# Rework of accumulator evacuation, PSUM bank kinds and pool sizes in the woven fast path of a four-layer graph kernel

A Trainium2 kernel in Tile, reviewed for correctness before it was run.

## The reference

~~~python
import numpy as np
import jax
import jax.numpy as jnp
def _softmax(x, axis=-1):
    return jax.nn.softmax(x, axis=axis)
def _gelu(x):
    return jax.nn.gelu(x, approximate=True)
def _silu(x):
    return jax.nn.silu(x)
def _sigmoid(x):
    return jax.nn.sigmoid(x)
def _layernorm(x, axis=-1, eps=1e-5):
    m = jnp.mean(x, axis=axis, keepdims=True)
    v = jnp.var(x, axis=axis, keepdims=True)
    return (x - m) / jnp.sqrt(v + eps)
def _scatter_add(tgt, idx, src, axis=0):
    return tgt.at[idx].add(src)
def _segment_sum(src, seg, n):
    return jax.ops.segment_sum(src, seg, n)
kernel_name = 'mk_adj_preln_d4_adj_64_02088e'
def setup_inputs(seed: int = 0):
    np.random.seed(seed)
    _w = jnp.asarray
    def _rec_inputs():
        import jax
        import jax.numpy as jnp
        _gk = jax.random.key(seed)
        x = -9.806e-05 + 1 * jax.random.normal(jax.random.fold_in(_gk, 1), (4096, 64), jnp.float32)
        _a = jax.random.bernoulli(jax.random.fold_in(_gk, 2), 0.0078125, (4096, 4096))
        _af = _a.astype(jnp.float32)
        adj = _af
        return x, adj
    x, adj = _rec_inputs()
    def _L0_gnn_setup():
        import jax, jax.numpy as jnp
        import numpy as np
        N, D_IN, D_OUT = (8192, 64, 64)
        MAX_NEIGH = 100
        DECAY = 0.5
        key = jax.random.key(seed)
        k1, k2, k3, k4 = jax.random.split(key, 4)
        stdv = 1.0 / np.sqrt(D_OUT)
        inputs = {'input': jax.random.normal(k1, (N, D_IN), dtype=jnp.float32), 'adj': jax.random.randint(k2, (N, N), 0, 2).astype(jnp.float32), 'weight': jax.random.uniform(k3, (D_IN, D_OUT), minval=-stdv, maxval=stdv, dtype=jnp.float32), 'bias': jax.random.uniform(k4, (D_OUT,), minval=-stdv, maxval=stdv, dtype=jnp.float32)}
        return inputs
    _L0_gnn_all = _L0_gnn_setup()
    _L0_gnn_in = {k: v for k, v in _L0_gnn_all.items() if k in ('weight', 'bias', )}
    del _L0_gnn_all
    def _L1_gnn_setup():
        import jax, jax.numpy as jnp
        import numpy as np
        import math
        N = 12288
        D = 64
        SCALE0 = math.log(10.0)
        def lorentz_linear(x, W, b, scale):
            h = x @ W.T + b
            time = jax.nn.sigmoid(h[:, :1]) * jnp.exp(scale) + 1.1
            xn = h[:, 1:]
            sq = jnp.clip(jnp.sum(xn * xn, axis=-1, keepdims=True), 1e-08, None)
            s = (time * time - 1.0) / sq
            return jnp.concatenate([time, xn * jnp.sqrt(s)], axis=-1)
        key = jax.random.key(seed)
        ks = jax.random.split(key, 8)
        stdv = 1.0 / math.sqrt(D)
        x = jax.random.normal(ks[0], (N, D), dtype=jnp.float32)
        adj = (jax.random.uniform(ks[1], (N, N)) < 0.002).astype(jnp.float32)
        W = jax.random.uniform(ks[2], (D, D), minval=-stdv, maxval=stdv, dtype=jnp.float32)
        Wq = jax.random.uniform(ks[3], (D, D), minval=-stdv, maxval=stdv, dtype=jnp.float32)
        Wk = jax.random.uniform(ks[4], (D, D), minval=-stdv, maxval=stdv, dtype=jnp.float32)
        z = jnp.zeros((D,), dtype=jnp.float32)
        sc = jnp.asarray(SCALE0, dtype=jnp.float32)
        return {'x': x, 'adj': adj, 'W': W, 'b': z, 'scale': sc, 'Wq': Wq, 'bq': z, 'scale_q': sc, 'Wk': Wk, 'bk': z, 'scale_k': sc, 'att_bias': jnp.asarray(20.0, dtype=jnp.float32), 'att_scale': jnp.asarray(math.sqrt(D), dtype=jnp.float32)}
    _L1_gnn_all = _L1_gnn_setup()
    _L1_gnn_in = {k: v for k, v in _L1_gnn_all.items() if k in ('W', 'b', 'scale', 'Wq', 'bq', 'scale_q', 'Wk', 'bk', 'scale_k', 'att_bias', 'att_scale', )}
    del _L1_gnn_all
    def _L2_gnn_setup():
        import jax, jax.numpy as jnp
        import numpy as np
        N, D = (12288, 64)
        def _ggc(x, adj, W, wih, whh, bih, bhh):
            m = adj @ (x @ W)
            gi = m @ wih.T + bih
            gh = x @ whh.T + bhh
            i_r, i_z, i_n = jnp.split(gi, 3, axis=-1)
            h_r, h_z, h_n = jnp.split(gh, 3, axis=-1)
            r = jax.nn.sigmoid(i_r + h_r)
            z = jax.nn.sigmoid(i_z + h_z)
            n = jnp.tanh(i_n + r * h_n)
            return (1.0 - z) * n + z * x
        key = jax.random.key(seed)
        ks = jax.random.split(key, 8)
        s = 1.0 / np.sqrt(D)
        return {'x': jax.random.normal(ks[0], (N, D), jnp.float32), 'adj': jax.random.uniform(ks[1], (N, N), jnp.float32), 'W1': jax.random.normal(ks[2], (D, D), jnp.float32) * s, 'wih1': jax.random.normal(ks[3], (3 * D, D), jnp.float32) * s, 'whh1': jax.random.normal(ks[4], (3 * D, D), jnp.float32) * s, 'bih1': jnp.zeros((3 * D,), jnp.float32), 'bhh1': jnp.zeros((3 * D,), jnp.float32), 'W2': jax.random.normal(ks[5], (D, D), jnp.float32) * s, 'wih2': jax.random.normal(ks[6], (3 * D, D), jnp.float32) * s, 'whh2': jax.random.normal(ks[7], (3 * D, D), jnp.float32) * s, 'bih2': jnp.zeros((3 * D,), jnp.float32), 'bhh2': jnp.zeros((3 * D,), jnp.float32)}
    _L2_gnn_all = _L2_gnn_setup()
    _L2_gnn_in = {k: v for k, v in _L2_gnn_all.items() if k in ('W1', 'wih1', 'whh1', 'bih1', 'bhh1', 'W2', 'wih2', 'whh2', 'bih2', 'bhh2', )}
    del _L2_gnn_all
    def _L3_gnn_setup():
        import jax, jax.numpy as jnp
        import numpy as np
        EPS = 1e-15
        TANH_CLAMP = 15.0
        ARTANH_BOUND = 1.0 - 1e-05
        DEN_EPS = 1e-10
        def _norm(x):
            return jnp.maximum(jnp.linalg.norm(x, axis=-1, keepdims=True), EPS)
        def _artanh(x):
            return jnp.arctanh(jnp.clip(x, -ARTANH_BOUND, ARTANH_BOUND))
        def _tanh(x):
            return jnp.tanh(jnp.clip(x, -TANH_CLAMP, TANH_CLAMP))
        def mobius_matvec(W, x):
            x_norm = _norm(x)
            mx = x @ W
            mx_norm = _norm(mx)
            res = _tanh(mx_norm / x_norm * _artanh(x_norm)) * (mx / mx_norm)
            zero = jnp.all(mx == 0.0, axis=-1, keepdims=True)
            return jnp.where(zero, 0.0, res)
        def mobius_scalar_mul(r, x):
            x_norm = _norm(x)
            return _tanh(r * _artanh(x_norm)) * (x / x_norm)
        def lambda_x(x):
            return 2.0 / jnp.maximum(1.0 - jnp.sum(x * x, axis=-1, keepdims=True), EPS)
        def weighted_midpoint_lincomb(A, X):
            gamma = lambda_x(X)
            num = A @ (gamma * X)
            den = A @ (gamma - 1.0)
            sgn = jnp.where(den >= 0.0, 1.0, -1.0)
            den = sgn * jnp.maximum(jnp.abs(den), DEN_EPS)
            two_mean = num / den
            mid = mobius_scalar_mul(0.5, two_mean)
            alpha = jnp.sum(A, axis=1, keepdims=True)
            return mobius_scalar_mul(alpha, mid)
        def expmap0(u):
            un = _norm(u)
            return _tanh(un) * (u / un)
        def logmap0(y):
            yn = _norm(y)
            return _artanh(yn) * (y / yn)
        key = jax.random.key(seed)
        k1, k2, k3 = jax.random.split(key, 3)
        n, d_in, d_out = (10000, 64, 64)
        X = jax.random.normal(k1, (n, d_in), jnp.float32)
        X = 0.7 * X / (1.0 + jnp.linalg.norm(X, axis=-1, keepdims=True))
        A_hat = jax.random.uniform(k2, (n, n), jnp.float32) / n
        W = jax.random.normal(k3, (d_in, d_out), jnp.float32) * 0.01
        return {'X': X, 'A_hat': A_hat, 'W': W}
    _L3_gnn_all = _L3_gnn_setup()
    _L3_gnn_in = {k: v for k, v in _L3_gnn_all.items() if k in ('W', )}
    del _L3_gnn_all
    return {
        "x": x,
        "adj": adj,
        "L0_gnn_weight": _L0_gnn_in["weight"],
        "L0_gnn_bias": _L0_gnn_in["bias"],
        "L1_gnn_W": _L1_gnn_in["W"],
        "L1_gnn_b": _L1_gnn_in["b"],
        "L1_gnn_scale": _L1_gnn_in["scale"],
        "L1_gnn_Wq": _L1_gnn_in["Wq"],
        "L1_gnn_bq": _L1_gnn_in["bq"],
        "L1_gnn_scale_q": _L1_gnn_in["scale_q"],
        "L1_gnn_Wk": _L1_gnn_in["Wk"],
        "L1_gnn_bk": _L1_gnn_in["bk"],
        "L1_gnn_scale_k": _L1_gnn_in["scale_k"],
        "L1_gnn_att_bias": _L1_gnn_in["att_bias"],
        "L1_gnn_att_scale": _L1_gnn_in["att_scale"],
        "L2_gnn_W1": _L2_gnn_in["W1"],
        "L2_gnn_wih1": _L2_gnn_in["wih1"],
        "L2_gnn_whh1": _L2_gnn_in["whh1"],
        "L2_gnn_bih1": _L2_gnn_in["bih1"],
        "L2_gnn_bhh1": _L2_gnn_in["bhh1"],
        "L2_gnn_W2": _L2_gnn_in["W2"],
        "L2_gnn_wih2": _L2_gnn_in["wih2"],
        "L2_gnn_whh2": _L2_gnn_in["whh2"],
        "L2_gnn_bih2": _L2_gnn_in["bih2"],
        "L2_gnn_bhh2": _L2_gnn_in["bhh2"],
        "L3_gnn_W": _L3_gnn_in["W"],
    }
def reference(x, adj, L0_gnn_weight, L0_gnn_bias, L1_gnn_W, L1_gnn_b, L1_gnn_scale, L1_gnn_Wq, L1_gnn_bq, L1_gnn_scale_q, L1_gnn_Wk, L1_gnn_bk, L1_gnn_scale_k, L1_gnn_att_bias, L1_gnn_att_scale, L2_gnn_W1, L2_gnn_wih1, L2_gnn_whh1, L2_gnn_bih1, L2_gnn_bhh1, L2_gnn_W2, L2_gnn_wih2, L2_gnn_whh2, L2_gnn_bih2, L2_gnn_bhh2, L3_gnn_W):
    import jax
    import jax.numpy as jnp
    def _L0_gnn_ref(input, adj, weight, bias):
        import jax, jax.numpy as jnp
        import numpy as np
        N, D_IN, D_OUT = (8192, 64, 64)
        MAX_NEIGH = 100
        DECAY = 0.5
        support = input @ weight
        mask = (adj != 0).astype(support.dtype)
        rank = jnp.cumsum(mask, axis=1)
        deg = rank[:, -1:]
        k = jnp.minimum(deg, float(MAX_NEIGH))
        pos = rank - (deg - k)
        w = mask * jnp.where(pos > 0, DECAY ** (k - pos), 0.0)
        out = w @ support + bias
        return out
    def _L1_gnn_ref(x, adj, W, b, scale, Wq, bq, scale_q, Wk, bk, scale_k, att_bias, att_scale):
        import jax, jax.numpy as jnp
        import numpy as np
        import math
        N = 12288
        D = 64
        SCALE0 = math.log(10.0)
        def lorentz_linear(x, W, b, scale):
            h = x @ W.T + b
            time = jax.nn.sigmoid(h[:, :1]) * jnp.exp(scale) + 1.1
            xn = h[:, 1:]
            sq = jnp.clip(jnp.sum(xn * xn, axis=-1, keepdims=True), 1e-08, None)
            s = (time * time - 1.0) / sq
            return jnp.concatenate([time, xn * jnp.sqrt(s)], axis=-1)
        h = lorentz_linear(x, W, b, scale)
        q = lorentz_linear(h, Wq, bq, scale_q)
        k = lorentz_linear(h, Wk, bk, scale_k)
        qm = jnp.concatenate([-q[:, :1], q[:, 1:]], axis=-1)
        att = 2.0 + 2.0 * (qm @ k.T)
        att = jax.nn.sigmoid(att / att_scale + att_bias)
        att = adj * att
        support = att @ h
        inner = -support[:, :1] ** 2 + jnp.sum(support[:, 1:] ** 2, axis=-1, keepdims=True)
        denorm = jnp.sqrt(jnp.clip(jnp.abs(-inner), 1e-08, None))
        return support / denorm
    def _L2_gnn_ref(x, adj, W1, wih1, whh1, bih1, bhh1, W2, wih2, whh2, bih2, bhh2):
        import jax, jax.numpy as jnp
        import numpy as np
        N, D = (12288, 64)
        def _ggc(x, adj, W, wih, whh, bih, bhh):
            m = adj @ (x @ W)
            gi = m @ wih.T + bih
            gh = x @ whh.T + bhh
            i_r, i_z, i_n = jnp.split(gi, 3, axis=-1)
            h_r, h_z, h_n = jnp.split(gh, 3, axis=-1)
            r = jax.nn.sigmoid(i_r + h_r)
            z = jax.nn.sigmoid(i_z + h_z)
            n = jnp.tanh(i_n + r * h_n)
            return (1.0 - z) * n + z * x
        h = jax.nn.relu(_ggc(x, adj, W1, wih1, whh1, bih1, bhh1))
        return jax.nn.relu(_ggc(h, adj, W2, wih2, whh2, bih2, bhh2))
    def _L3_gnn_ref(X, A_hat, W):
        import jax, jax.numpy as jnp
        import numpy as np
        EPS = 1e-15
        TANH_CLAMP = 15.0
        ARTANH_BOUND = 1.0 - 1e-05
        DEN_EPS = 1e-10
        def _norm(x):
            return jnp.maximum(jnp.linalg.norm(x, axis=-1, keepdims=True), EPS)
        def _artanh(x):
            return jnp.arctanh(jnp.clip(x, -ARTANH_BOUND, ARTANH_BOUND))
        def _tanh(x):
            return jnp.tanh(jnp.clip(x, -TANH_CLAMP, TANH_CLAMP))
        def mobius_matvec(W, x):
            x_norm = _norm(x)
            mx = x @ W
            mx_norm = _norm(mx)
            res = _tanh(mx_norm / x_norm * _artanh(x_norm)) * (mx / mx_norm)
            zero = jnp.all(mx == 0.0, axis=-1, keepdims=True)
            return jnp.where(zero, 0.0, res)
        def mobius_scalar_mul(r, x):
            x_norm = _norm(x)
            return _tanh(r * _artanh(x_norm)) * (x / x_norm)
        def lambda_x(x):
            return 2.0 / jnp.maximum(1.0 - jnp.sum(x * x, axis=-1, keepdims=True), EPS)
        def weighted_midpoint_lincomb(A, X):
            gamma = lambda_x(X)
            num = A @ (gamma * X)
            den = A @ (gamma - 1.0)
            sgn = jnp.where(den >= 0.0, 1.0, -1.0)
            den = sgn * jnp.maximum(jnp.abs(den), DEN_EPS)
            two_mean = num / den
            mid = mobius_scalar_mul(0.5, two_mean)
            alpha = jnp.sum(A, axis=1, keepdims=True)
            return mobius_scalar_mul(alpha, mid)
        def expmap0(u):
            un = _norm(u)
            return _tanh(un) * (u / un)
        def logmap0(y):
            yn = _norm(y)
            return _artanh(yn) * (y / yn)
        XW = mobius_matvec(W, X)
        AXW = weighted_midpoint_lincomb(A_hat, XW)
        return expmap0(jax.nn.relu(logmap0(AXW)))
    h = jnp.maximum(_layernorm(x, axis=-1), 0.0)
    x = x + _L0_gnn_ref(h, adj, L0_gnn_weight, L0_gnn_bias)
    h = jnp.maximum(_layernorm(x, axis=-1), 0.0)
    x = x + _L1_gnn_ref(h, adj, L1_gnn_W, L1_gnn_b, L1_gnn_scale, L1_gnn_Wq, L1_gnn_bq, L1_gnn_scale_q, L1_gnn_Wk, L1_gnn_bk, L1_gnn_scale_k, L1_gnn_att_bias, L1_gnn_att_scale)
    h = jnp.maximum(_layernorm(x, axis=-1), 0.0)
    x = x + _L2_gnn_ref(h, adj, L2_gnn_W1, L2_gnn_wih1, L2_gnn_whh1, L2_gnn_bih1, L2_gnn_bhh1, L2_gnn_W2, L2_gnn_wih2, L2_gnn_whh2, L2_gnn_bih2, L2_gnn_bhh2)
    h = jnp.maximum(_layernorm(x, axis=-1), 0.0)
    x = x + _L3_gnn_ref(h, adj, L3_gnn_W)
    return x
~~~

## The kernel before

This version deadlocked:

~~~text
DeadlockException: Deadlock detected!
Tile ps_l_4775 (needed by I-4776, InstMatmult from kernel.py::607) is waiting for a slot of tag 'two' of pool 'fps' (bufs=2); all of that tag's slots are held by ih_4748, rz_4747.
Tile stage_4826 (needed by I-4827, InstDMACopy from kernel.py::980) is waiting for a slot of tag 'b4' of pool 'fb4' (bufs=4); all of that tag's slots are held by stage_4738, stage_4756, stage_4799, stage_4813.
If the tiles on a line above must be live at the same time, raise bufs= for their tag or give some of them another tag.
  line 1232, in kernel: with tile.TileContext(nc) as tc:
~~~

Parts that the change does not touch are left out, as marked.

~~~python
import math
from contextlib import ExitStack
import concourse.bass as bass
import concourse.tile as tile
from concourse import mybir
from concourse.masks import make_identity
from concourse._compat import with_exitstack
F32 = mybir.dt.float32
BF16 = mybir.dt.bfloat16
I32 = mybir.dt.int32
AF = mybir.ActivationFunctionType
ALU = mybir.AluOpType
AX = mybir.AxisListType
I16 = mybir.dt.int16
F8 = mybir.dt.float8e4
P = 128
D = 64
NH = 2
CW = 512
MAX_NEIGH = 100.0
OFF = 200.0
E23 = float(2 ** 23)
LN_EPS = 1e-5
NORM_EPS2 = 1e-30
ARTANH_BOUND = 1.0 - 1e-05
TANH_CLAMP = 15.0
DEN_EPS = 1e-10
ARTANH_MAX = math.atanh(0.9999899864196777)
W3 = 3 * (D + 1) + 1
@with_exitstack
def general_kernel(ctx: ExitStack, tc: tile.TileContext, t: dict, out: bass.AP):
    nc = tc.nc
    adjT = t["adjT"]
    N = adjT.shape[0]
    NB = N // P
    HB = NB // NH
    HN = N // NH
    NCH = HN // CW
    const = ctx.enter_context(tc.tile_pool(name="const", bufs=1))
    keep = ctx.enter_context(tc.tile_pool(name="keep", bufs=1))
    adjp = ctx.enter_context(tc.tile_pool(name="adj", bufs=2))
    edge = ctx.enter_context(tc.tile_pool(name="edge", bufs=2))
    feat = ctx.enter_context(tc.tile_pool(name="feat", bufs=2))
    nm = ctx.enter_context(tc.tile_pool(name="nm", bufs=5))
    small = ctx.enter_context(tc.tile_pool(name="small", bufs=16))
    accp = ctx.enter_context(tc.tile_pool(name="acc", bufs=1, space=bass.MemoryType.PSUM))
    wkp = ctx.enter_context(tc.tile_pool(name="wk", bufs=2, space=bass.MemoryType.PSUM))
    def bcast(ap, shape):
        return ap.to_broadcast(shape)
    def load(name, shape, src):
        w = const.tile(shape, F32, name=name)
        nc.scalar.dma_start(w, src)
        return w
    def load_aug(name, w_src, b_src):
        w = const.tile([D + 1, w_src.shape[1]], F32, name=name)
# ... lines 56 to 62 left out
    X = []
    x_nm = t["x"].rearrange("(b p) d -> p b d", p=P)
    for h in range(NH):
        xh = keep.tile([P, HB, D], F32, name=f"X{h}")
        nc.sync.dma_start(xh, x_nm[:, h * HB:(h + 1) * HB, :])
        X.append(xh)
    ident = const.tile([P, P], F32, name="ident")
# ... lines 70 to 88 left out
    att_mul = const.tile([P, 1], F32, name="att_mul")
    nc.vector.reciprocal(att_mul, att_scale)
    nc.vector.tensor_scalar(att_mul, att_mul, 2.0, None, op0=ALU.mult)
    att_add = const.tile([P, 1], F32, name="att_add")
    nc.vector.tensor_tensor(att_add, att_mul, att_bias, ALU.add)
    diff = const.tile([P, P], F32, name="diff")
    nc.gpsimd.iota(diff, pattern=[[-1, P]], base=0, channel_multiplier=1,
                   allow_small_or_imprecise_dtypes=True)
    after = const.tile([P, P], F32, name="after")
    nc.vector.tensor_scalar(after, diff, 0.0, None, op0=ALU.is_gt)
    tri = const.tile([P, P], BF16, name="tri")
    nc.vector.scalar_tensor_tensor(tri, ident, -OFF, after, op0=ALU.mult, op1=ALU.add)
    ones = const.tile([P, P], BF16, name="ones")
    nc.vector.memset(ones, 1.0)
    exp_bias = const.tile([P, 1], F32, name="exp_bias")
    nc.vector.memset(exp_bias, (127.0 - OFF) * E23)
    def nm_tile(name="nm", **kw):
        return nm.tile([P, HB, D], F32, tag=kw.pop("tag", "nm"), name=name, **kw)
    def stat(name="st"):
        return small.tile([P, HB], F32, tag="st", name=name)
# ... lines 109 to 134 left out
    def to_fm(src, dst):
        for g in range(HB // 8):
            ps = wkp.tile([P, 1024], F32, tag="wk", name="ps_t")
# ... lines 138 to 141 left out
    def to_pairs(src, dst):
        for g in range(src.shape[1] // 8):
            ps = wkp.tile([P, 1024], F32, tag="wk", name="ps_t")
# ... lines 145 to 148 left out
    def fm_tile(name="fm", **kw):
        return feat.tile([D + 1, HN], F32, tag=kw.pop("tag", "fm"), name=name, **kw)
    def linear(fm, w, k):
        ps = wkp.tile([P, HB, D], F32, tag="wk", name="ps_l")
# ... lines 153 to 155 left out
    def to_nm(src, rows_in, slot, use):
        per = 1024 // slot
        for g in range(HB // per):
            ps = wkp.tile([P, per, slot], F32, tag="wk", name="ps_n")
# ... lines 160 to 164 left out
    def aggregate(m, lhs, weigh, descending, evac, post):
        pairs = list(range(NB // 2))[::-1] if descending else list(range(NB // 2))
        packed = m == D
        for h in range(NH):
            n_acc = NCH // 2 if packed else NCH
            banks = [accp.tile([P, CW], F32, tag=f"acc{c}", name=f"acc{c}") for c in range(n_acc)]
# ... lines 171 to 182 left out
            for i, pair in enumerate(pairs):
                a = adjp.tile([P, 2, HN], F32, tag="a", name="a")
# ... lines 185 to 199 left out
    def evac_copy(m):
        def evac(h, accs):
            agg[h] = feat.tile([D + 2, HN], F32, tag="agg", name="agg", bufs=2)
# ... lines 203 to 211 left out
    S = {}
    def s_tile(layer, h, w=D):
        s = keep.tile([P, HB, D + 2], F32, tag="S", name=f"S{layer}_{h}", bufs=4)
# ... lines 215 to 225 left out
    def weigh0(h, i, pair, s, a):
        if i == 0 and s == 0:
            later[h] = edge.tile([P, HN], BF16, tag="later", name="later", bufs=1)
        ws = {}
        cols = slice(s * 1024, (s + 1) * 1024)
        for j in (1, 0):
            first = i == 0 and j == 1
            mask = edge.tile([P, 1024], BF16, tag="mask", name="mask", bufs=3)
            nc.vector.tensor_scalar(mask, a[:, j, cols], 0.0, None, op0=ALU.not_equal)
            ps = wkp.tile([P, 1024], F32, tag="wk", name="cnt")
# ... lines 236 to 245 left out
            e = edge.tile([P, 1024], F32, tag="e1", name="expo")
            nc.scalar.activation(e, ps, AF.Identity, bias=exp_bias, scale=-E23)
            ws[j] = edge.tile([P, 1024], I32, tag="e2", name="w", bufs=4)
# ... lines 249 to 251 left out
    def evac0(h, accs):
        agg[h] = feat.tile([D + 2, HN], F32, tag="agg", name="agg", bufs=2)
        for c in range(NCH):
            nc.scalar.activation(agg[h][:D, c * CW:(c + 1) * CW], accs[c], AF.Identity, bias=b0)
    def post0(h):
        def add(g, n, ps):
            nc.vector.tensor_tensor(X[h][:, g:g + n, :], X[h][:, g:g + n, :], ps, ALU.add)
        to_nm(agg[h], D, D, add)
        pre1(h)
    qT, kT = {}, {}
    def lorentz(fm, w, es, dst, negate_time):
        hs = nm_tile("hs")
        nc.scalar.activation(hs, linear(fm, w, D + 1), AF.Copy)
# ... lines 265 to 276 left out
    def pre1(h):
# ... lines 278 to 287 left out
        kT[h] = feat.tile([P, HN // 2], F32, tag="kT", name="kT", bufs=2)
# ... lines 289 to 291 left out
        qT[h] = feat.tile([P, HN], F32, tag="qT", name="qT", bufs=2)
        for g in range(HB // 8):
            ps = wkp.tile([P, 1024], F32, tag="wk", name="ps_t")
# ... lines 295 to 299 left out
    def weigh1(h, i, pair, s, a):
        kb = kT[pair // (HB // 2)][:, (pair % (HB // 2)) * P:(pair % (HB // 2) + 1) * P]
        ws = {}
        for c in (2 * s, 2 * s + 1):
            cols = slice(c * CW, (c + 1) * CW)
            ps = wkp.tile([P, 2, CW], F32, tag="wk", name="score")
# ... lines 306 to 308 left out
            g = edge.tile([P, 2, CW], F32, tag="e1", name="sig")
            nc.scalar.activation(g, ps, AF.Sigmoid, bias=att_add, scale=att_mul)
            w = edge.tile([P, 2, CW], F32, tag="e2", name="att", bufs=4)
            nc.vector.tensor_tensor(w, g, a[:, :, cols], ALU.mult)
            ws[c] = w
        return lambda j, c: ws[c][:, j, :]
    def post1(h):
        sup = nm_tile("sup")
        def take(g, n, ps):
# ... lines 318 to 329 left out
    G, GT = {}, {}
    def source2(h, step, g, gT):
        G[step, h], GT[step, h] = g, gT
        to_fm(g, gT)
# ... lines 334 to 338 left out
    def gates(h, step, dst):
        _, wih, whh = ggc_w[step]
        mT, xT, x = agg[h], GT[step, h], G[step, h]
        for g in range(HB // 4):
            ps = wkp.tile([P, 4, 4 * D], F32, tag="wk", name="gate")
# ... lines 344 to 350 left out
            rz = feat.tile([P, 4, 2 * D], F32, tag="rz", name="rz", bufs=2)
            nc.scalar.activation(rz, ps[:, :, :2 * D], AF.Sigmoid)
            n = feat.tile([P, 4, D], F32, tag="cand", name="cand", bufs=2)
# ... lines 354 to 356 left out
            d = feat.tile([P, 4, D], F32, tag="upd", name="upd", bufs=2)
# ... lines 358 to 360 left out
            nc.vector.tensor_scalar(dst[:, g * 4:g * 4 + 4, :], d, 0.0, None, op0=ALU.max)
    def post2a(h):
        g = nm_tile("g1", tag="g1", bufs=2)
        gates(h, 0, g)
        source2(h, 1, g, fm_tile("g1T", tag="kT", bufs=2))
    def post2b(h):
        o = nm_tile("o2")
        gates(h, 1, o)
# ... lines 369 to 375 left out
    def artanh(x):
# ... lines 377 to 391 left out
        low = small.tile([P, HB], I32, tag="low", name="low", bufs=2)
# ... lines 393 to 399 left out
    def rescale(v, length, n):
        nc.vector.tensor_tensor(length, length, recip(n), ALU.mult)
        nc.vector.tensor_tensor(v, v, rows(length), ALU.mult)
    def pre3(h):
        hn = nm_tile("h3")
        relu_ln(X[h], hn)
# ... lines 406 to 455 left out
    for h in range(NH):
        pre0(h)
    aggregate(D, lhs_of(0), weigh0, True, evac0, post0)
    aggregate(D, lhs_of(1), weigh1, False, evac_copy(D), post1)
    aggregate(D, lhs_of(2), plain, False, evac_copy(D), post2a)
    aggregate(D, lhs_of(3), plain, False, evac_copy(D), post2b)
    aggregate(D + 2, lhs_of(4), plain, False, evac_copy(D + 2), post3)
NQ = 4
QB = 8
CB = 4
W0 = float(2.0 ** 27)
class Layout:
    def __init__(self):
        self.n = 0
        self.at = {}
        for name, width in (("w0", 2 * D), ("w1", 2 * D), ("wkq", 4 * D), ("gw1", 2 * D), ("gw2", 2 * D),
                            ("w3", 2 * D), ("b1", D), ("bkq", 2 * D), ("b0", 1), ("gb1", 6), ("gb2", 6),
                            ("scales", 5), ("g1", 8 * D), ("g2", 8 * D)):
            self.at[name] = slice(self.n, self.n + width)
            self.n += width
class Weave:
# ... lines 477 to 485 left out
    def draw(self, n=1):
        for _ in range(n):
            for work in self.work[:self.width]:
                if next(work, self) is self:
                    self.work.remove(work)
    def until(self, key, ready):
        while key not in ready:
            self.draw()
    def finish(self):
        while self.work:
            self.draw()
@with_exitstack
def fast_kernel(ctx: ExitStack, tc: tile.TileContext, t: dict, out: bass.AP, flag: bass.AP):
    nc = tc.nc
    adjT = t["adjT"]
    N = adjT.shape[0]
    NB = N // P
    L = Layout()
    const = ctx.enter_context(tc.tile_pool(name="fconst", bufs=1))
    b1p = ctx.enter_context(tc.tile_pool(name="fb1", bufs=8))
    b2p = ctx.enter_context(tc.tile_pool(name="fb2", bufs=23))
    b4p = ctx.enter_context(tc.tile_pool(name="fb4", bufs=4))
    small = ctx.enter_context(tc.tile_pool(name="fsmall", bufs=48))
    psp = ctx.enter_context(tc.tile_pool(name="fps", bufs=1, space=bass.MemoryType.PSUM))
    dram = ctx.enter_context(tc.tile_pool(name="fdram", bufs=1, space=bass.MemoryType.DRAM))
    def one(name):
        return psp.tile([P, CW], F32, tag="one", name=name, bufs=4)
    def two(name):
        return psp.tile([P, 2 * CW], F32, tag="two", name=name, bufs=2)
    def bank(kind, name):
        return one(name) if kind == 1 else two(name)[:, :CW]
    def b2(name, shape=(P, QB, D), dtype=F32):
        return b2p.tile(list(shape), dtype, tag="b2", name=name)
    def stat(name, n):
        return small.tile([P, 2 * QB], F32, tag="st", name=name)[:, :n]
    V, S_, G_ = nc.vector, nc.scalar, nc.gpsimd
    ctx.enter_context(tc.manual_schedule())
    weave = Weave()
    W = const.tile([P, L.at["scales"].stop], F32, name="W")
    x_nm = t["x"].rearrange("(b p) d -> p b d", p=P)
    xq = {}
    def load_x(q):
        xq[q] = b2(f"x{q}")
        nc.scalar.dma_start(xq[q], x_nm[:, q * QB:(q + 1) * QB, :])
    load_x(NQ - 1)
    S_.dma_start(W, t["consts"][:, :L.at["scales"].stop])
    for q in range(NQ - 1)[::-1]:
        load_x(q)
    def w(name, a=0, b=None):
        s = L.at[name]
        return W[:, s.start + a:s.stop if b is None else s.start + b]
    ident = const.tile([P, P], F32, name="fident")
    make_identity(nc, ident)
# ... lines 539 to 542 left out
    tri = const.tile([P, P], BF16, name="ftri")
    V.scalar_tensor_tensor(tri, ident, -MAX_NEIGH, after, op0=ALU.mult, op1=ALU.add)
    upd = const.tile([P, P], BF16, name="fupd")
    V.tensor_scalar(upd, tri, -1.0, 1.0, op0=ALU.mult, op1=ALU.add)
    both = const.tile([P, D], F32, name="both")
    V.tensor_tensor(both, ident[:, :D], ident[:, D:], ALU.add)
    es = const.tile([P, 3], F32, name="es")
    S_.activation(es, w("scales", 0, 3), AF.Exp)
    att_mul = const.tile([P, 1], F32, name="fatt_mul")
    V.reciprocal(att_mul, w("scales", 4, 5))
    V.tensor_scalar(att_mul, att_mul, 2.0, None, op0=ALU.mult)
    att_add = const.tile([P, 1], F32, name="fatt_add")
    V.tensor_tensor(att_add, att_mul, w("scales", 3, 4), ALU.add)
    gate_b = const.tile([P, 4], F32, name="gate_b")
    for i in (1, 2):
        V.tensor_tensor(gate_b[:, 2 * i - 2:2 * i], w(f"gb{i}", 0, 2), w(f"gb{i}", 3, 5), ALU.add)
    A8 = [[const.tile([P, 2, 2 * CW], F8, name=f"A{q}_{i}") for i in range(NB // 2)] for q in range(NQ)]
    def rows(s, width=D):
        return s[:, :, None].to_broadcast([P, s.shape[1], width])
    def squares(v, nb=QB):
        sq = b2("sq")[:, :nb, :v.shape[2]]
        S_.activation(sq, v, AF.Square)
        yield from hop("AD")
        s = stat("ss", nb)
        V.tensor_reduce(s, sq, AX.X, ALU.add)
# ... lines 568 to 572 left out
    def rsqrt(v, eng):
        n = v.shape[1]
        guess = small.tile([P, 2 * QB], I32, tag="st", name="guess")[:, :n]
# ... lines 576 to 591 left out
    def relu_ln(x, dst):
# ... lines 593 to 603 left out
        V.scalar_tensor_tensor(dst, xc, 0.0, rows(r), op0=ALU.max, op1=ALU.mult)
    hop = weave.hop
    def mm(o, lhsT, rhs, start=True, stop=True):
        nc.tensor.matmul(o, lhsT, rhs, start=start, stop=stop, skip_group_check=True)
    def like(o, rhs):
        return o if len(rhs.shape) == 2 else o.rearrange("p (j n) -> p j n", n=rhs.shape[2])
    def transpose4(src, kind, dst):
        yield from hop("DP")
        ps = bank(kind, "ps_t")
        for j in range(4):
            nc.tensor.transpose(ps[:, j * P:(j + 1) * P], src[:, 2 * j:2 * j + 2, :].rearrange("p t d -> p (t d)"), ident)
        yield from hop("PA")
        S_.activation(dst, ps, AF.Copy)
    def linear4(fm, weights, kind):
        yield from hop("AP")
        ps = bank(kind, "ps_l")
        for j in range(4):
            mm(ps[:, j * P:(j + 1) * P], fm[:, j * P:(j + 1) * P], weights)
        yield from hop("PD")
        return ps
    def flat(v):
        return v.rearrange("p b d -> p (b d)")
    def split3(ps, scale, hm, lo):
        S_.activation(hm[:, :, :D], ps, AF.Copy, scale=scale)
        r = b2("rest")
        yield from hop("AD")
        V.scalar_tensor_tensor(r, ps, scale, hm[:, :, :D], op0=ALU.mult, op1=ALU.subtract)
        yield from hop("DA")
        S_.activation(hm[:, :, D:], r, AF.Copy)
        yield from hop("AD")
        V.tensor_tensor(lo, r, hm[:, :, D:], ALU.subtract)
    HM, LO = {}, {}
    DONE = set()
    def parts(layer, q):
        HM[layer, q] = b2(f"hm{layer}_{q}", (P, QB, 2 * D), BF16)
        LO[layer, q] = b1p.tile([P, QB, D], BF16, tag="b1", name=f"lo{layer}_{q}")
        return HM[layer, q], LO[layer, q]
    def blocks(v):
        return v.rearrange("p (b d) -> p b d", d=D)
    def add_hm(acc, layer, b, c, rhs, first):
        o = like(acc[c], rhs)
        mm(o, HM[layer, b // QB][:, b % QB, :], rhs, start=first, stop=False)
    def add_lo(acc, layer, b, c, rhs, last):
        o = like(acc[c], rhs)[c * D:(c + 1) * D]
        mm(o, LO[layer, b // QB][:, b % QB, :], rhs, start=False, stop=last)
    def evac(acc, bias=None):
        a = [b2(f"agg{c}", (P, CW)) for c in (0, 1)]
        if bias is None:
            S_.activation(a[0], acc[0], AF.Copy)
            V.tensor_copy(a[1], acc[1])
        else:
            S_.activation(a[0], acc[0], AF.Identity, bias=bias)
            V.tensor_scalar(a[1], acc[1], bias, None, op0=ALU.add)
        yield from hop("AP")
        return a
    def to_nm(a, kind):
        ps = bank(kind, "ps_n")
        for b in range(QB):
            mm(ps[:, b * D:(b + 1) * D], a[b // CB][:, (b % CB) * P:(b % CB + 1) * P], both)
            if b == 3:
                yield from hop("DP")
            elif b % 2:
                yield
        return blocks(ps)
    def pre0(q):
        h = b2("h0")
        yield from relu_ln(xq[q], h)
        fm = b2("h0T", (P, CW))
        yield from transpose4(h, 1, fm)
        yield from split3(blocks((yield from linear4(fm, w("w0"), 1))), W0, *parts(0, q))
    tiles = [(q, b) for q in range(NQ) for b in range(NB)[::-1]]
    loaded = {}
    def load0(n):
        if n < len(tiles):
            q, b = tiles[n]
            loaded[n] = b4p.tile([P, 2 * CW], F32, tag="b4", name="stage")
            nc.sync.dma_start(loaded[n], adjT[b * P:(b + 1) * P, q * 2 * CW:(q + 1) * 2 * CW])
    def stream0(q):
        cnt = [two(f"cnt{c}")[:, :CW] for c in (0, 1)]
        acc = [one(f"acc{c}") for c in (0, 1)]
        cols = [slice(c * CW, (c + 1) * CW) for c in (0, 1)]
        def turn(b):
            n = q * NB + NB - 1 - b
            a = A8[q][b // 2][:, b % 2, :]
            G_.tensor_copy(a, loaded.pop(n), saturate=False)
            load0(n + 4)
            wt = b2("w", (P, 2 * CW), I16)
            for c in (0, 1):
# ... lines 692 to 695 left out
                if c == 0:
                    S_.activation(wt[:, cols[c]], cnt[c], AF.Relu, scale=-128.0)
                else:
                    V.tensor_scalar(wt[:, cols[c]], cnt[c], -128.0, 0.0, op0=ALU.mult, op1=ALU.max)
            return [wt[:, x].bitcast(BF16) for x in cols]
# ... lines 701 to 710 left out
        for b in range(1, NB, 2)[::-1]:
            w0 = turn(b)
            weave.draw()
            if behind:
                add_first(*behind)
            weave.draw()
            w1 = turn(b - 1)
            weave.draw()
            if behind:
                add_second(*behind)
            weave.draw()
            behind = (b, w0, w1)
        add_first(*behind)
        add_second(*behind)
        return acc
    x_spill = {}
    q_spill = {}
    def post0(q, acc):
        X = b2(f"x{q}")
        nc.scalar.dma_start(X, x_nm[:, q * QB:(q + 1) * QB, :])
        a = yield from evac(acc, w("b0"))
        ps = yield from to_nm(a, 1)
        yield from hop("PD")
        V.tensor_tensor(X, X, ps, ALU.add)
        yield from pre1(q, X)
    S1, kT = {}, {}
    def lorentz(hs, e):
        n = len(hs) * QB
        tm, ss = stat("tm", n), stat("ss", n)
        for i, h in enumerate(hs):
            part = slice(i * QB, (i + 1) * QB)
            sq = b2("sq")[:, :, :D - 1]
            S_.activation(sq, h[:, :, 1:], AF.Square)
            S_.activation(tm[:, part], h[:, :, 0], AF.Sigmoid)
            yield from hop("AD")
            V.tensor_reduce(ss[:, part], sq, AX.X, ALU.add)
            V.tensor_scalar(tm[:, part], tm[:, part], e[i], 1.1, op0=ALU.mult, op1=ALU.add)
# ... lines 748 to 763 left out
    def pre1(q, X):
        h = b2("h1")
        yield from relu_ln(X, h)
        x_spill[q] = dram.tile([P, QB * D], F32, name=f"xs{q}")
        nc.sync.dma_start(x_spill[q], flat(X))
        fm = b2("h1T", (P, CW))
        yield from transpose4(h, 1, fm)
        hs = b2("hs")
        ps = yield from linear4(fm, w("w1"), 1)
        V.tensor_tensor(hs, blocks(ps), w("b1")[:, None, :].to_broadcast([P, QB, D]), ALU.add)
        yield from hop("DA")
        every = slice(0, QB)
        S1[q] = b2(f"S1_{q}")
        tm, f = yield from lorentz([hs], [es[:, 0:1]])
        yield from stretch(hs, tm, f, S1[q][:, :, None, :], every, 1.0)
        fm = b2("hlT", (P, CW))
        yield from transpose4(S1[q], 1, fm)
        hk, hq = b2("hk"), b2("hq")
        yield from hop("AP")
        for g in range(2):
            ps = one("ps_kq")
            for j in range(2):
                mm(ps[:, j * 2 * P:(j + 1) * 2 * P], fm[:, (2 * g + j) * P:(2 * g + j + 1) * P], w("wkq"))
            yield from hop("PD")
            v = ps.rearrange("p (b t d) -> p b t d", t=2, d=D)
# ... lines 789 to 796 left out
        for c in range(2):
            yield from stretch(hq, tm[:, QB:], f[:, QB:], ys[c], slice(c * CB, (c + 1) * CB), -1.0)
        kT[q] = b2(f"kT{q}", (P, CW))
        yield from transpose4(y, 1, kT[q])
        for c in range(2):
            qd = b2("qd", (P, CW))
            yield from transpose4(ys[c].rearrange("p b t d -> p (b t) d"), 1, qd)
            q_spill[q, c] = dram.tile([P, CW], F32, name=f"qs{q}_{c}")
            nc.scalar.dma_start(q_spill[q, c], qd)
    qd = {}
    def load1(q):
        if q < NQ:
            qd[q] = [b2("qd", (P, CW)) for _ in range(2)]
            for c in range(2):
                nc.sync.dma_start(qd[q][c], q_spill[q, c])
    def stream1(q):
        acc = [one(f"acc{c}") for c in (0, 1)]
        def weigh(i, c):
            kb = kT[i // 4][:, (i % 4) * P:(i % 4 + 1) * P]
            ps = two("score").rearrange("p (j n) -> p j n", j=2)
            for j in range(2):
                half = slice(j * D, (j + 1) * D)
                mm(ps[:, j, :], kb[half, :], qd[q][c][half, :])
            g = b4p.tile([P, 2, CW], F32, tag="b4", name="sig")
# ... lines 821 to 829 left out
        for i in range(NB // 2):
            if i == NB // 2 - 4:
                weave.finish()
            gs = []
            for c in (0, 1):
                gs.append(weigh(i, c))
                weave.draw(2 if q == 0 else 1)
            for c in (0, 1):
                if behind:
                    add(c, *behind)
                weave.draw(2 if q == 0 else 1)
            behind = (i, gs)
            if i == 8:
                load1(q + 1)
        for c in (0, 1):
            add(c, *behind)
        return acc
    X = {}
    def post1(q, acc, kind):
        X[q] = b2(f"X{q}")
        nc.sync.dma_start(flat(X[q]), x_spill[q])
        sup = b2("sup")
        a = yield from evac(acc)
        ps = yield from to_nm(a, kind)
        yield from hop("PA")
        sq = b2("sq")
        S_.activation(sq, ps, AF.Square)
        S_.activation(sup, ps, AF.Copy)
        yield from hop("AD")
        s = stat("space", QB)
        V.tensor_reduce(s, sq[:, :, 1:], AX.X, ALU.add)
        V.tensor_tensor(s, s, sq[:, :, 0], ALU.subtract)
        a = stat("abs", QB)
        V.tensor_scalar(a, s, -1.0, 1e-8, op0=ALU.mult, op1=ALU.max)
        V.tensor_tensor(s, s, a, ALU.max)
# ... lines 865 to 873 left out
        gT = b2("gT", (P, CW))
        yield from transpose4(g, kind, gT)
        yield from source2(q, 0, gT, kind)
    g_spill = {}
    def source2(q, step, gT, kind):
        g_spill[step, q] = dram.tile([P, CW], F32, name=f"gs{step}_{q}")
        nc.scalar.dma_start(g_spill[step, q], gT)
        ps = yield from linear4(gT, w(f"gw{step + 1}"), kind)
        yield from split3(blocks(ps), 1.0, *parts(2 + step, q))
        yield from hop("DP")
        DONE.add((2 + step, q))
    def a8(q, b):
        v = A8[q][b // 2][:, b % 2, :].rearrange("p (j c n) -> p c j n", c=2, n=P)
        return lambda c: v[:, c]
    state = {}
    def load2(step, q):
        lo, hi = slice(0, D), slice(D, P)
        mx = [b2(f"mx{c}", (P, CW)) for c in (0, 1)]
        xT = b2("xT", (P, CW))
        g = g_spill[step, q]
        nc.sync.dma_start(mx[0][lo, :], g[lo, :])
        nc.sync.dma_start(mx[1][hi, :], g[hi, :])
        nc.sync.dma_start(xT, g)
        state[step, q] = mx, xT
    def sum2(acc, layer, q, bs, checks=0):
        for i, b in enumerate(bs):
            for c in (0, 1):
                add_hm(acc, layer, b, c, a8(q, b)(c), b == 0)
            weave.draw()
            if i % 3 == 0 and checks > i // 3:
                check(1)
        for b in bs:
            for c in (0, 1):
                add_lo(acc, layer, b, c, a8(q, b)(c), b == NB - 1)
            if b % 2:
                weave.draw()
    def layer2(step, post):
        layer = 2 + step
        pieces = [range(k * QB, (k + 1) * QB) for k in range(NQ)]
        accs = {}
        for k, bs in enumerate(pieces[:-1]):
            weave.until((layer, k), DONE)
            for q in (0, 1):
                if k == 0:
                    accs[q] = [one(f"acc{c}") for c in (0, 1)]
                sum2(accs[q], layer, q, bs)
        weave.until((layer, NQ - 1), DONE)
        for q in range(NQ):
            load2(step, q)
            if q > 1:
                accs[q] = [one(f"acc{c}") for c in (0, 1)]
            for bs in pieces[-1:] if q < 2 else pieces:
                sum2(accs[q], layer, q, bs, 3)
            weave.add(post(q, accs.pop(q)))
    def gates(q, step, acc):
        lo, hi = slice(0, D), slice(D, P)
        mx, xT = state.pop((step, q))
        mt = b2("mt", (P, CW))
        for c, (own, other) in enumerate(((lo, hi), (hi, lo))):
            S_.activation(mt[other, :], acc[c][own, :], AF.Copy)
        yield from hop("AD")
        for c, (own, other) in enumerate(((lo, hi), (hi, lo))):
            V.tensor_tensor(mx[c][other, :], acc[c][other, :], mt[other, :], ALU.add)
        yield from hop("DP")
        gw, gb = gate_w[step], w(f"gb{step + 1}")
        rz, ih = two("rz"), two("ih")
        for i, o in enumerate((rz[:, :CW], rz[:, CW:], ih[:, CW:], ih[:, :CW])):
            for c in (0, 1):
                k = (4 * c + i) * D
                mm(o[lo if c == 0 else hi, :], gw[:, k:k + D], mx[c])
            yield
        yield from hop("PA")
        r, z = b2("r", (P, CW)), b2("z", (P, CW))
        S_.activation(r, rz[:, :CW], AF.Sigmoid, bias=gate_b[:, 2 * step:2 * step + 1])
        S_.activation(z, rz[:, CW:], AF.Sigmoid, bias=gate_b[:, 2 * step + 1:2 * step + 2])
        yield from hop("AD")
        V.scalar_tensor_tensor(r, ih[:, CW:], gb[:, 5:6], r, op0=ALU.add, op1=ALU.mult)
        V.tensor_tensor(r, r, ih[:, :CW], ALU.add)
        yield from hop("DA")
        S_.activation(r, r, AF.Tanh, bias=gb[:, 2:3])
        yield from hop("AD")
        V.tensor_tensor(xT, xT, r, ALU.subtract)
        V.tensor_tensor(xT, xT, z, ALU.mult)
        V.tensor_tensor(xT, xT, r, ALU.add)
        yield from hop("DA")
        S_.activation(xT, xT, AF.Relu)
        return xT
    def post2a(q, acc):
        x = yield from gates(q, 0, acc)
        yield from source2(q, 1, x, 2)
    def post2b(q, acc):
        o = yield from gates(q, 1, acc)
        yield from hop("AP")
        ps = two("ps_o")[:, :CW]
        for j in range(4):
            nc.tensor.transpose(ps[:, j * P:(j + 1) * P], o[:, j * P:(j + 1) * P], ident)
        yield from hop("PD")
        V.tensor_tensor(X[q], X[q], blocks(ps), ALU.add)
        yield from pre3(q)
    odd = const.tile([P, NQ * NB], F32, name="odd")
    todo = [(b, q) for b in range(NB) for q in range(NQ)]
    checked = []
    def load_check():
        if todo:
            b, q = todo.pop(0)
            stage = b4p.tile([P, 2 * CW], F32, tag="b4", name="stage")
            nc.sync.dma_start(stage, adjT[b * P:(b + 1) * P, q * 2 * CW:(q + 1) * 2 * CW])
            checked.append((stage, q * NB + b))
    def check(n):
        while n and (todo or checked):
            while todo and len(checked) < 3:
                load_check()
            stage, i = checked.pop(0)
            V.scalar_tensor_tensor(stage, stage, 0.0, stage, op0=ALU.not_equal, op1=ALU.not_equal,
                                   accum_out=odd[:, i:i + 1])
# ... lines 989 to 998 left out
    def artanh(x, nb=QB):
# ... lines 1000 to 1006 left out
        S_.activation(q, q, AF.Ln)
        yield from hop("AD")
        x2 = stat("x2", nb)
        V.tensor_tensor(x2, xc, xc, ALU.mult)
        p = stat("po", nb)
        V.tensor_scalar(p, x2, 1.0 / 13, None, op0=ALU.mult)
        for k in (11, 9, 7, 5, 3):
            V.scalar_tensor_tensor(p, p, 1.0 / k, x2, op0=ALU.add, op1=ALU.mult)
        V.scalar_tensor_tensor(p, p, 1.0, xc, op0=ALU.add, op1=ALU.mult)
        V.tensor_scalar(q, q, 0.5, None, op0=ALU.mult)
        low = small.tile([P, 2 * QB], I32, tag="st", name="flow")[:, :nb]
        V.tensor_scalar(low, xc, 0.25, None, op0=ALU.is_lt)
        V.copy_predicated(q, low, p)
        return q
    S3 = {}
    def pre3(q):
        hn = b2("h3")
        yield from relu_ln(X[q], hn)
        fm = b2("h3T", (P, CW))
        yield from transpose4(hn, 2, fm)
        ps = yield from linear4(fm, w("w3"), 2)
        mx = b2("mxn")
        S_.activation(mx, blocks(ps), AF.Copy)
        xn, xr = yield from norm(hn)
        mn, mr = yield from norm(mx)
        a = yield from artanh(xn)
        V.tensor_tensor(a, a, mn, ALU.mult)
        V.tensor_tensor(a, a, xr, ALU.mult)
        V.tensor_scalar(a, a, TANH_CLAMP, None, op0=ALU.min)
        yield from hop("DA")
        S_.activation(a, a, AF.Tanh)
        yield from hop("AD")
        g = stat("gam", QB)
        V.tensor_tensor(g, a, a, ALU.mult)
# ... lines 1041 to 1046 left out
        for c in range(2):
            half = slice(c * CB, (c + 1) * CB)
            v = b2("s3v", (P, CB, D + 1))
            V.tensor_tensor(v[:, :, :D], mx[:, half, :], rows(a[:, half]), ALU.mult)
            V.tensor_scalar(v[:, :, D], g[:, half], -1.0, None, op0=ALU.add)
            s = S3[q, c] = b2(f"S3_{q}_{c}", (P, CB, W3), BF16)
            e = D + 1
            yield from hop("DA")
            S_.activation(s[:, :, :e], v, AF.Copy)
            yield from hop("AD")
            V.tensor_tensor(v, v, s[:, :, :e], ALU.subtract)
            yield from hop("DA")
            S_.activation(s[:, :, e:2 * e], v, AF.Copy)
            yield from hop("AD")
            V.tensor_tensor(s[:, :, 2 * e:3 * e], v, s[:, :, e:2 * e], ALU.subtract)
            G_.memset(s[:, :, 3 * e:], 1.0)
        yield from hop("DP")
        DONE.add((4, q))
    out_nm = out.rearrange("(b p) d -> p b d", p=P)
    dst = {}
    def sum3(u, lo, hi):
        if u not in dst:
            if (u // 2) % 2 == 0:
                v = [one("acc3") for _ in range(2)]
            else:
                v = two("acc3")
                v = [v[:, :CW], v[:, CW:]]
            dst[u] = [x.rearrange("p (k n) -> p k n", k=2) for x in v]
        for d in range(CB):
            o = dst[u][d // 2][:, d % 2, :W3]
            cols = slice((u % 2) * CW + d * P, (u % 2) * CW + (d + 1) * P)
            for b in range(lo, hi):
                mm(o, A8[u // 2][b // 2][:, b % 2, cols], S3[b // QB, b % QB // CB][:, b % CB, :],
                   start=b == 0 and d % 2 == 0, stop=b == NB - 1)
                if b % 4 == 3:
                    weave.draw()
    def layer3():
        late = NB - QB
        first = (0, 1, 2)
        for k in range(NQ - 1):
            weave.until((4, k), DONE)
            for u in first:
                sum3(u, k * QB, k * QB + QB)
        weave.until((4, NQ - 1), DONE)
        for u in range(2 * NQ):
            sum3(u, late if u in first else 0, NB)
            weave.add(post3(u, dst.pop(u)))
            check(6)
    def post3(u, banks):
        e = D + 1
        v = b2("num")[:, :CB, :]
        den, alpha = stat("den", CB), stat("alpha", CB)
        n65 = b2("n65", (P, CB, e))
        for k in range(2):
            o, ps = n65[:, 2 * k:2 * k + 2, :], banks[k]
            S_.activation(o, ps[:, :, :e], AF.Copy)
            V.tensor_copy(alpha[:, 2 * k:2 * k + 2], ps[:, :, 3 * e])
            yield from hop("AD")
            V.tensor_tensor(o, o, ps[:, :, e:2 * e], ALU.add)
            V.tensor_tensor(o, o, ps[:, :, 2 * e:3 * e], ALU.add)
# ... lines 1107 to 1127 left out
        S_.activation(th, th, AF.Tanh)
        yield from hop("AD")
        V.tensor_tensor(th, th, nr, ALU.mult)
        V.tensor_tensor(v, v, rows(th), ALU.mult)
        x = X[u // 2][:, (u % 2) * CB:(u % 2 + 1) * CB, :]
        V.tensor_tensor(x, x, v, ALU.add)
        nc.sync.dma_start(out_nm[:, u * CB:(u + 1) * CB, :], x)
    for n in range(4):
        load0(n)
    weave.add(pre0(NQ - 1))
    weave.finish()
    for q in range(NQ - 1)[::-1]:
        weave.add(pre0(q))
    weave.room = dict(DA=1, DP=2, AP=2, AD=1, DG=1, GD=3)
    for q in range(NQ):
        weave.add(post0(q, stream0(q)))
    load1(0)
    weave.room = dict(DA=3, DP=4, AP=2, AD=1, DG=3, GD=3)
    for q in range(NQ):
        weave.add(post1(q, stream1(q), 1 if q < NQ - 1 else 2))
    weave.room = dict(DA=2, DP=3, AP=2, AD=2, PA=2, PD=2, DG=2, GD=5)
    weave.width = 2
    gate_w = []
    for step in range(2):
        gate_w.append(b2(f"g{step}", (P, 8 * D)))
        nc.sync.dma_start(gate_w[step], t["consts"][:, L.at[f"g{step + 1}"]])
        layer2(step, post2b if step else post2a)
    layer3()
    weave.finish()
    check(len(todo) + len(checked))
    total = stat("total", 1)
    V.tensor_reduce(total, odd, AX.X, ALU.add)
    flag_ps = one("flag_ps")
    ones = const.tile([P, 1], F32, name="fones")
# ... lines 1162 to 1164 left out
def pack_consts(given):
    import numpy as np
    L = Layout()
# ... lines 1168 to 1177 left out
    diag("wkq", np.concatenate([given("L1_gnn_Wk").T, given("L1_gnn_Wq").T], 1))
    diag("w3", given("L3_gnn_W"))
    put("b1", np.broadcast_to(given("L1_gnn_b"), (P, D)))
    put("bkq", np.broadcast_to(np.concatenate([given("L1_gnn_bk"), given("L1_gnn_bq")]), (P, 2 * D)))
    put("b0", given("L0_gnn_bias").reshape(D, 1))
    for i, name in enumerate(("scale", "scale_q", "scale_k", "att_bias", "att_scale")):
        put("scales", np.broadcast_to(given("L1_gnn_" + name).reshape(1, 1), (P, 1)), 0, i)
    for i in (1, 2):
        diag(f"gw{i}", given(f"L2_gnn_W{i}"))
        ih, hh = given(f"L2_gnn_wih{i}").T, given(f"L2_gnn_whh{i}").T
        for par in range(2):
            x, m = (0, D) if par == 0 else (D, 0)
            for g, (wm, wx) in enumerate(((0, 0), (1, 1), (None, 2), (2, None))):
                col = (4 * par + g) * D
# ... lines 1192 to 1200 left out
def kernel(**inputs):
# ... lines 1202 to 1227 left out
    for name, a in host.items():
        arrays[f"in_{name}"] = np.ascontiguousarray(a)
        aps[name] = nc.dram_tensor(f"in_{name}", a.shape, mybir.dt.from_np(a.dtype), kind="ExternalInput").ap()
    out = nc.dram_tensor("out_x", host["x"].shape, F32, kind="ExternalOutput").ap()
    with tile.TileContext(nc) as tc:
        with tc.tile_pool(name="flag", bufs=1) as flagp:
            flag = flagp.tile([1, 1], I32, name="flag")
# ... lines 1235 to 1241 left out
~~~

## The change

The fast path weaves per-quarter epilogues as Python generators between the big adjacency matmul streams, under a manual schedule. In layers 0 to 2 this version empties each stream's PSUM accumulators at once, through `evac` called inline and a new `take2`, so an epilogue there no longer holds accumulator banks while it waits its turn. Epilogues that can overlap another quarter's gates, `post2b(2)` excepted, move to the single-bank tag, and layer 3 delays its first two-bank accumulator until the last gates are done. One more 2 KiB work slot is paid for by halving the small statistics pool.

~~~diff
--- before.py
+++ after.py
@@ -502,11 +502,11 @@
     NB = N // P
     L = Layout()
     const = ctx.enter_context(tc.tile_pool(name="fconst", bufs=1))
     b1p = ctx.enter_context(tc.tile_pool(name="fb1", bufs=8))
-    b2p = ctx.enter_context(tc.tile_pool(name="fb2", bufs=23))
+    b2p = ctx.enter_context(tc.tile_pool(name="fb2", bufs=24))
     b4p = ctx.enter_context(tc.tile_pool(name="fb4", bufs=4))
-    small = ctx.enter_context(tc.tile_pool(name="fsmall", bufs=48))
+    small = ctx.enter_context(tc.tile_pool(name="fsmall", bufs=24))
     psp = ctx.enter_context(tc.tile_pool(name="fps", bufs=1, space=bass.MemoryType.PSUM))
     dram = ctx.enter_context(tc.tile_pool(name="fdram", bufs=1, space=bass.MemoryType.DRAM))
     def one(name):
         return psp.tile([P, CW], F32, tag="one", name=name, bufs=4)
@@ -653,11 +653,11 @@
             V.tensor_copy(a[1], acc[1])
         else:
             S_.activation(a[0], acc[0], AF.Identity, bias=bias)
             V.tensor_scalar(a[1], acc[1], bias, None, op0=ALU.add)
-        yield from hop("AP")
         return a
     def to_nm(a, kind):
+        yield from hop("AP")
         ps = bank(kind, "ps_n")
         for b in range(QB):
             mm(ps[:, b * D:(b + 1) * D], a[b // CB][:, (b % CB) * P:(b % CB + 1) * P], both)
             if b == 3:
@@ -724,12 +724,11 @@
         add_second(*behind)
         return acc
     x_spill = {}
     q_spill = {}
-    def post0(q, acc):
+    def post0(q, a):
         X = b2(f"x{q}")
         nc.scalar.dma_start(X, x_nm[:, q * QB:(q + 1) * QB, :])
-        a = yield from evac(acc, w("b0"))
         ps = yield from to_nm(a, 1)
         yield from hop("PD")
         V.tensor_tensor(X, X, ps, ALU.add)
         yield from pre1(q, X)
@@ -844,13 +843,12 @@
         for c in (0, 1):
             add(c, *behind)
         return acc
     X = {}
-    def post1(q, acc, kind):
+    def post1(q, a, kind):
         X[q] = b2(f"X{q}")
         nc.sync.dma_start(flat(X[q]), x_spill[q])
         sup = b2("sup")
-        a = yield from evac(acc)
         ps = yield from to_nm(a, kind)
         yield from hop("PA")
         sq = b2("sq")
         S_.activation(sq, ps, AF.Square)
@@ -923,18 +921,21 @@
             if q > 1:
                 accs[q] = [one(f"acc{c}") for c in (0, 1)]
             for bs in pieces[-1:] if q < 2 else pieces:
                 sum2(accs[q], layer, q, bs, 3)
-            weave.add(post(q, accs.pop(q)))
-    def gates(q, step, acc):
+            take2(q, step, accs.pop(q))
+            weave.add(post(q))
+    def take2(q, step, acc):
         lo, hi = slice(0, D), slice(D, P)
-        mx, xT = state.pop((step, q))
+        mx = state[step, q][0]
         mt = b2("mt", (P, CW))
         for c, (own, other) in enumerate(((lo, hi), (hi, lo))):
             S_.activation(mt[other, :], acc[c][own, :], AF.Copy)
-        yield from hop("AD")
         for c, (own, other) in enumerate(((lo, hi), (hi, lo))):
             V.tensor_tensor(mx[c][other, :], acc[c][other, :], mt[other, :], ALU.add)
+    def gates(q, step):
+        lo, hi = slice(0, D), slice(D, P)
+        mx, xT = state.pop((step, q))
         yield from hop("DP")
         gw, gb = gate_w[step], w(f"gb{step + 1}")
         rz, ih = two("rz"), two("ih")
         for i, o in enumerate((rz[:, :CW], rz[:, CW:], ih[:, CW:], ih[:, :CW])):
@@ -957,20 +958,22 @@
         V.tensor_tensor(xT, xT, r, ALU.add)
         yield from hop("DA")
         S_.activation(xT, xT, AF.Relu)
         return xT
-    def post2a(q, acc):
-        x = yield from gates(q, 0, acc)
-        yield from source2(q, 1, x, 2)
-    def post2b(q, acc):
-        o = yield from gates(q, 1, acc)
+    def post2a(q):
+        x = yield from gates(q, 0)
+        yield from source2(q, 1, x, 1 if q < NQ - 1 else 2)
+    def post2b(q):
+        o = yield from gates(q, 1)
         yield from hop("AP")
-        ps = two("ps_o")[:, :CW]
+        DONE.add(("gates", q))
+        kind = 1 if q < NQ - 2 else 2
+        ps = bank(kind, "ps_o")
         for j in range(4):
             nc.tensor.transpose(ps[:, j * P:(j + 1) * P], o[:, j * P:(j + 1) * P], ident)
         yield from hop("PD")
         V.tensor_tensor(X[q], X[q], blocks(ps), ALU.add)
-        yield from pre3(q)
+        yield from pre3(q, kind)
     odd = const.tile([P, NQ * NB], F32, name="odd")
     todo = [(b, q) for b in range(NB) for q in range(NQ)]
     checked = []
     def load_check():
@@ -1018,14 +1021,14 @@
         V.tensor_scalar(low, xc, 0.25, None, op0=ALU.is_lt)
         V.copy_predicated(q, low, p)
         return q
     S3 = {}
-    def pre3(q):
+    def pre3(q, kind):
         hn = b2("h3")
         yield from relu_ln(X[q], hn)
         fm = b2("h3T", (P, CW))
-        yield from transpose4(hn, 2, fm)
-        ps = yield from linear4(fm, w("w3"), 2)
+        yield from transpose4(hn, kind, fm)
+        ps = yield from linear4(fm, w("w3"), kind)
         mx = b2("mxn")
         S_.activation(mx, blocks(ps), AF.Copy)
         xn, xr = yield from norm(hn)
         mn, mr = yield from norm(mx)
@@ -1082,12 +1085,14 @@
                     weave.draw()
     def layer3():
         late = NB - QB
         first = (0, 1, 2)
-        for k in range(NQ - 1):
-            weave.until((4, k), DONE)
-            for u in first:
-                sum3(u, k * QB, k * QB + QB)
+        for us in ((0, 1), (2,)):
+            for k in range(NQ - 1):
+                weave.until((4, k), DONE)
+                for u in us:
+                    sum3(u, k * QB, k * QB + QB)
+            weave.until(("gates", NQ - 1), DONE)
         weave.until((4, NQ - 1), DONE)
         for u in range(2 * NQ):
             sum3(u, late if u in first else 0, NB)
             weave.add(post3(u, dst.pop(u)))
@@ -1139,13 +1144,13 @@
     for q in range(NQ - 1)[::-1]:
         weave.add(pre0(q))
     weave.room = dict(DA=1, DP=2, AP=2, AD=1, DG=1, GD=3)
     for q in range(NQ):
-        weave.add(post0(q, stream0(q)))
+        weave.add(post0(q, evac(stream0(q), w("b0"))))
     load1(0)
     weave.room = dict(DA=3, DP=4, AP=2, AD=1, DG=3, GD=3)
     for q in range(NQ):
-        weave.add(post1(q, stream1(q), 1 if q < NQ - 1 else 2))
+        weave.add(post1(q, evac(stream1(q)), 1 if q < NQ - 1 else 2))
     weave.room = dict(DA=2, DP=3, AP=2, AD=2, PA=2, PD=2, DG=2, GD=5)
     weave.width = 2
     gate_w = []
     for step in range(2):
~~~

## The check

The check is the build for the chip, then a run in the instruction-level simulator with its race detector on. The run must end, and the outputs must be finite and agree with the reference within bounds. The ways it can end:

A. it passes
B. a data race: two accesses to the same memory (SBUF, PSUM or DRAM) that nothing orders, a PSUM bank conflict among them
C. a semaphore race: a wait that different increments can meet, or an increment or clear that is not ordered with a wait and can change what the wait sees
D. deadlock or hang: instructions wait on each other for ever, whether the build finds the cycle, the simulator stops, or the run times out
E. NaN or inf turns up in an output or on the way
F. wrong values: finite, but they differ from the reference by more than the check allows
G. a read of memory that was never written or still holds another tile's data, or an access out of bounds
H. the build refuses the kernel: no space, an operand or instruction that the hardware rules do not allow, or a check of the builder such as low-precision accumulation
I. the chip stops the program with an error

## The review, before the run

**The earlier deadlock.** `post2a(0)` ran 12 draws ahead of `post2a(1)` (one `sum2` piece is 8 + 4 draws). Its `ps_l` asked for a `two` slot while `rz` and `ih` held both. ACT's read of `ps_l` was then queued ahead of ACT's read of `rz`, which closed a cycle. Now `1 if q < NQ - 1 else 2` sends that `ps_l` to tag `one`.

**Tag `one` (4 slots), layer 2.**
- Quarters 0 and 1 hold all four slots in the first phase. The only epilogue then alive is `post1(3)` or `post2a(3)`, both kind 2.
- `post2a` takes about 30 draws. Quarters 2 and 3 give 48 draws each, so `post2a(0..2)` are finished before step 1 takes four accumulators.
- In quarters 2 and 3 there are two accumulators plus at most one bank for each of two epilogues, so four. `take2` reads the old accumulators before the next ones are written.

**Tag `one`, layer 3.** `dst[0]` and `dst[1]` take all four slots. `post2b(0)` and `post2b(1)` are kind 1, but their PSUM use ends after `linear4`, near draw 42. They have 108 and 96 draws by then. Safe.

**Tag `two` (2 slots).**
- Gates of successive quarters in step 0 are at least 12 draws apart. `ih` is last read at draw 12 and the follower writes `rz` at its draw 4. Safe.
- `dst[2]` waits on `weave.until(("gates", NQ - 1), DONE)`. `dst[3]` waits on `(4, 3)`.
- `post2b(2)` uses kind 2 while `post2b(3)` is in its gates. This is the least trusted place. With width 2, quarter 2 leads by at least 12 draws.
- At a lead of 12, `ps_o` arrives at draw 8 of quarter 3. PE waits for `rz`, which ACT reads at draw 10 with nothing blocked in front of it. No cycle.
- A cycle needs `ps_t` or `ps_l` to be taken at draw 7 or 8 of quarter 3, so that its ACT read precedes the sigmoid. If the unseen `relu_ln` and `norm` both hop through GpSimd, an epilogue is about 87 draws and the lead about 21. `ps_t` then lands near draw 15, after `ih` is freed. If `norm` stays on VectorE, `ps_t` lands near draw 5 and only stalls. Two more hops would hit the window.

**Tag `b2` (24 slots).** Step 1, quarter 3 is the peak. It has X 4, HM 4, `gate_w` 1 and two `load2` sets 6, making 15, plus about 4 for each of two running epilogues: 22 or 23. It fits narrowly. `stream0` and `stream1` come to about 19 to 21, including the early `a` pair.

**Tag `st` (24 slots).** Interleaving happens only at yields. One active `artanh` holds about 10 and a suspended partner about 7. It fits. `b1` needs at most 8, for layers 2 and 3 together.

**SBUF.** `A8` 128 KiB, `b2` 48, `b4` 16 and `b1` 8 make 200 KiB of the roughly 208 KiB usable that the Trainium skill's page on SBUF gives. Constants of about 6.3 KiB and 1.5 KiB of statistics come close to the limit. The net growth is 512 bytes. One unseen 512-byte constant could break it.

**Generators and arguments.** `evac` and `take2` contain no yield, so they run inline. `to_nm` gained the `AP` hop. `post0`, `post1`, `post2a`, `post2b` and `pre3` match their callers. `gates` pops `state` after `take2` has only peeked at it.

**Data and ordering.** `take2` writes the halves of `mx` that `load2` does not. Tile orders ACT, VectorE and PE on each bank. DRAM spills are tiles, so they are tracked too.

**PSUM flags.** `sum3` sets `start` only for `b == 0 and d % 2 == 0`. The odd column block then finds its bits cleared and overwrites, as the Trainium skill's PSUM page describes for disjoint columns of one bank.

**Numerics.** The arithmetic is unchanged; only its place in the order moved.

Chances: A 0.61, B 0.02, C 0.01, D 0.24, E 0.01, F 0.04, G 0.01, H 0.05, I 0.01.

Forecast: A

## The result

The version passed the check. It also gave the right result on a Trainium2 chip.

## Why

**The cycle that the earlier run shows.** Take each hop as costing its `weave.room` value. In the earlier version `rz` then comes at draw 6 of a `post2a`. `post2a(0)` runs 12 draws ahead of `post2a(1)` and is drawn first.

The printed numbers fit this, with one number per tile and instruction and with each check's vector instruction numbered just before its stage:

- 4747–4750: `rz`, `ih`, first gate pair.
- 4751–4754: one `sum2` pair, second gate pair.
- 4755–4757: the check around `stage_4756`.
- 4758–4764: one `sum2` pair, Relu, DRAM tile, spill DMA, third gate pair.
- 4765–4774: four `add_lo` matmuls, fourth gate pair, four `add_lo` matmuls.
- 4775: `ps_l`.

So the holders `rz_4747` and `ih_4748` of `post2a(1)` come first. The waiter `ps_l_4775` of `post2a(0)` comes after them and after all gate matmuls. Two draws later ACT gets `S_.activation(hm[:, :, :D], ps, ...)` from `post2a(0)`. In the same draw, behind it, comes the sigmoid of `rz` from `post2a(1)`.

PE waits for a `two` slot. The slot waits for the sigmoid. The sigmoid waits behind a copy that needs PE. The stuck `b4` stage follows: its slots are freed by vector instructions behind the stall.

**What breaks it.** `source2(q, 1, x, 1 if q < NQ - 1 else 2)` takes `ps_l` of quarters 0 to 2 from tag `one`. Early evacuation alone would not have done so. It removes the AD hop from both quarters alike, so `ps_l` falls at follower draw 8 and the copy still precedes the sigmoid at draw 10 (by count, not run).

**Tag `one`, four slots.** `take2(q, step, accs.pop(q))` puts the reads of the old accumulators in code before `weave.add` and before the next pair is written. Quarter 3 must stay on tag `two`. Step 1 gives all four `one` slots to quarters 0 and 1, and their last piece waits for `(3, 3)`, which needs that `ps_l`. Kind 1 there would close a new cycle (not run).

**Tag `two` in layer 3.** `sum3` gives units 0 and 1 two `one` banks each, and unit 2 one `two` slot until `post3` has read it after its last sum. `gates` of quarter 3 needs both `two` slots. `weave.until(("gates", NQ - 1), DONE)` stands before unit 2's first write, and the mark is set after the Relu, when every read of `rz` and `ih` is in code. With unit 2's first write before those gates, `dst[2]` could hold a slot for S3 data that only quarter 3 can supply (not run). `post2b(0)` and `post2b(1)` take kind 1, and layer 3 takes those banks only after `(4, 0)`.

**Generators.** `evac` lost its only `yield`, so it runs inline and returns a list. The hop moved to the head of `to_nm`. A `yield` left in `evac` would have made `a[b // CB]` index a generator (not run).

**Values.** `take2` peeks with `state[step, q][0]` and `gates` pops later. `take2` writes only the halves of `mx` that `load2` does not. The arithmetic and the `start` flags are unchanged.

**Not settled.** The bodies of `hop`, `relu_ln` and `norm` and part of `check` are left out. So the margin between `post2b(2)` on tag `two` and the gates of `post2b(3)` is known only to suffice. No run shows whether `b2` needs 24 slots, or how few `st` slots would do.

## On a chip

The Trainium skill's PSUM page says that the `has_written` bits keep whatever the previous kernel left and that a mistake there gives wrong numbers without an error, so the start flags are worth checking by reading as well as by a run. In the code `sum3` starts each bank with `start=b == 0 and d % 2 == 0`, and the reported chip run gave the right result; nothing shown covers other inputs or timings.

## The review in hindsight

The forecast was right. The deciding step was: "Its `ps_l` asked for a `two` slot while `rz` and `ih` held both. ACT's read of `ps_l` was then queued ahead of ACT's read of `rz`". The numbers from `rz_4747` to `ps_l_4775` fit this, including the lead of 12 draws.

The slot ledgers for `one` and `two` then covered other places, among them `dst[2]` behind the gates mark.

One gap remains. The review did not say that the earlier evacuation leaves the dangerous order in place, so that for `post2a` the tag carries the whole cure. Its own draw count, with the sigmoid at draw 10, would have shown it.

The review's least trusted place, behind the 0.24 on a deadlock, was `post2b(2)` and `post2b(3)` sharing `two`, where the deciding bodies are left out. That doubt was fair.

## What to carry to other kernels

When generators are woven under a manual schedule, place each slot's taker and its holders' readers in every engine's queue; a holder's read queued behind work that needs the waiting tile can close a cycle. When epilogues are moved to another bank tag, count that tag in every phase, because accumulators may hold all of it just when an epilogue they wait for needs one. A tile that stays live until the end must not take its slot before the last user that needs every slot of that tag.
